# A change to a kernel

A Trainium2 kernel in raw Bass. Each change is traced through the code before it is run; then its result is given, and at the end why.

## The inputs

From the reference program:

~~~python
kernel_name = 'mk_decoder_postln_d2_seqx_r8_0d206c'
~~~

The reference program's inputs, by name, type and shape:

~~~text
x: float32 [2, 512, 128]
ctx_768: float32 [2, 32, 96]
mask_BxS2_bk0: bool [2, 32]
mask_BxS_bf1: bool [2, 512]
mask_BxS2_bf1: bool [2, 32]
L0_attn_W_in: float32 [512, 128]
L0_attn_conv_w: float32 [256, 1, 4]
L0_attn_conv_b: float32 [256]
L0_attn_W_gates: float32 [512, 256]
L0_attn_b_gates: float32 [512]
L0_attn_forget_base: float32 [256]
L0_attn_W_out: float32 [128, 256]
L0_attn_gamma1: float32 [128]
L0_attn_gamma2: float32 [128]
L0_attn_W_grow: float32 [512, 128]
L0_attn_W_shrink: float32 [128, 256]
L0_xattn_W_q: float32 [128, 512]
L0_xattn_W_k: float32 [96, 512]
L0_xattn_W_v: float32 [96, 512]
L0_xattn_W_o: float32 [512, 128]
L0_xattn_b_o: float32 [128]
L0_ffn_w_ln1: float32 [128]
L0_ffn_w_ln2: float32 [128]
L0_ffn_W_kvd: float32 [128, 32]
L0_ffn_W_qd: float32 [128, 32]
L0_ffn_W_ku: float32 [32, 64]
L0_ffn_W_qu: float32 [32, 64]
L0_ffn_W_vu: float32 [32, 128]
L0_ffn_W_ropeq: float32 [32, 64]
L0_ffn_W_ropek: float32 [128, 64]
L0_ffn_W_o: float32 [128, 128]
L0_ffn_Wg_s: float32 [128, 128]
L0_ffn_Wu_s: float32 [128, 128]
L0_ffn_Wd_s: float32 [128, 128]
L0_ffn_Wg_r: float32 [7, 128, 128]
L0_ffn_Wu_r: float32 [7, 128, 128]
L0_ffn_Wd_r: float32 [7, 128, 128]
L0_ffn_W_router: float32 [128, 7]
L0_ffn_routing_bias: float32 [7]
L1_attn_A: float32 [128, 16]
L1_attn_Wd: float32 [128, 128]
L1_attn_bd: float32 [128]
L1_attn_Wb: float32 [16, 128]
L1_attn_bb: float32 [16]
L1_attn_Wc: float32 [16, 128]
L1_attn_bc: float32 [16]
L1_xattn_Wq: float32 [128, 128]
L1_xattn_Wk: float32 [96, 128]
L1_xattn_Wv: float32 [96, 128]
L1_xattn_W_film_in: float32 [128, 256]
L1_xattn_b_film_in: float32 [256]
L1_xattn_W_film_out: float32 [128, 256]
L1_xattn_b_film_out: float32 [256]
L1_xattn_g_norm_in: float32 [128]
L1_xattn_b_norm_in: float32 [128]
L1_xattn_g_norm_out: float32 [128]
L1_xattn_b_norm_out: float32 [128]
L1_xattn_g_ffn: float32 [128]
L1_xattn_b_ffn: float32 [128]
L1_xattn_W1: float32 [128, 512]
L1_xattn_b1: float32 [512]
L1_xattn_W2: float32 [512, 128]
L1_xattn_b2: float32 [128]
L1_xattn_log_dt: float32 [128]
L1_xattn_A_re: float32 [128, 64]
L1_xattn_A_im: float32 [128, 64]
L1_xattn_C_re: float32 [128, 64]
L1_xattn_C_im: float32 [128, 64]
L1_xattn_D_skip: float32 [128]
L1_xattn_mod_gate: float32 []
L1_ffn_gate_w: float32 [8, 128]
L1_ffn_wg: float32 [8, 128, 176]
L1_ffn_wu: float32 [8, 128, 176]
L1_ffn_wd: float32 [8, 176, 128]
L1_ffn_swg: float32 [128, 352]
L1_ffn_swu: float32 [128, 352]
L1_ffn_swd: float32 [352, 128]
~~~

## The kernel

This version passes the check below. Parts that the changes do not touch are left out, as marked.

~~~python
import math
from contextlib import ExitStack
import concourse.bass as bass
import numpy as np
from concourse import mybir
F32 = mybir.dt.float32
BF16 = mybir.dt.bfloat16
U8 = mybir.dt.uint8
U32 = mybir.dt.uint32
ALU = mybir.AluOpType
ACT = mybir.ActivationFunctionType
X = mybir.AxisListType.X
B, T, D = 2, 512, 128
NT = T // 128
J = 32
CD = 96
H0, H1 = 8, 4
NH, HD = 16, 8
E0, E1 = 7, 8
U0 = E0 + 1
SH0 = 1
I1 = 176
SH1 = -(-2 * I1 // 128)
RB1 = E1 * I1 // 128
UB1 = SH1 + RB1
NS = 16
PA, PB_ = 16, 32
NF = 512
NFB = NF // 128
BIG = 2.0 ** 100
TWO_PI = 6.283184
ROUND = 1.5 * 2.0 ** 23
PRODUCTS = 6
ZROWS = 21
MROWS = PRODUCTS * HD + ZROWS
KROWS = MROWS + 3
def _ln(t):
    return [f"{t}.sq", f"{t}.l", f"{t}.r"]
_U = list(range(U0))
_N = list(range(NS))
_K = list(range(UB1))
PAIRS = range(NH // 2)
GROUPS, UNITS = NH // 4, 10
STAGE_ENDS = {3: 0, 7: 1, 9: 2}
PV_LAG, YC_LAG, YT_LAG = 2, 12, 14
def attention_events(n):
    out = []
    g, r = divmod(n - PV_LAG, UNITS)
    if g >= 0 and r in STAGE_ENDS:
        out.append(("pv", g, STAGE_ENDS[r]))
    g, r = divmod(n - YT_LAG, UNITS)
    if 0 <= g < GROUPS and r == 0:
        out.append(("yT", g, 0))
    return out
def unit_steps(k, units, shared, p):
    out = []
    if k < units:
        out += [f"{p}g{k}", f"{p}u{k}"]
        if k == shared:
            out += [f"{p}wt"]
        if k >= shared:
            out += [f"{p}w{k}"]
    return out + ([f"{p}d{k}"] if k else [])
LAG = YT_LAG - UNITS + 1
_ATT_PE = [x for n in range(GROUPS * UNITS + LAG)
           for x in ([f"su{n}"] if n < GROUPS * UNITS else [])
           + [f"pv{g}.{i}" if kind == "pv" else f"yT{g}" for kind, g, i in attention_events(n)]]
_ATT_ACT = [x for n in range(GROUPS * UNITS + LAG)
            for x in ([f"su{n}"] if n < GROUPS * UNITS else []) + ([f"yc{(n - YC_LAG) // UNITS}"]
                                                                   if n >= YC_LAG and (n - YC_LAG) % UNITS == 0 else [])]
SPLIT = ["kk", "qq", "kr", "qr", "kl", "ql"]
STEPS = {
    "pe": [
        "h1.ss", "z0", "z1", "z2", "z3", "g0", "g1", "g2", "g3", "rg", "h4.ss", "gr0", "gr1", "gr2", "gr3", "shr",
        "ln1.c", "ln1.v", "xa.s0", "xa.s1", "xa.t0", "xa.t1", "xa.o", "ln2.c", "ln2.v",
        "m1.ss", "lat", "kf", "q0", "q1", "v",
# ... lines 77 to 85 left out
    "act": [
        "h1.sq", "h1.l", "h1.r", "cv0", "cv1", "gg0", "gg1", "tf0", "tf1", "ti0", "ti1",
        "al0", "al1", "sa0", "sa1", "lb0", "lb1", "hb0", "hb1", "h4.sq", "h4.l", "h4.r", "gm0", "gm1", *_ln("ln1"),
        "xa.e0", "xa.e1", "xa.a0", "xa.a1", *_ln("ln2"), "m1.sq", "m1.l", "m1.n", "m1.m", "m1.r", "lat",
        "kh", "qh", "km", "qm", "v", "nmt", *_ATT_ACT, "yt",
        "f1.sq", "f1.l", "f1.n", "f1.m", "f1.r", *[x for u in _U for x in [f"sl{u}"] + ["wt"] * (u == SH0)], *_ln("ln3"),
        "bc", "ab", "ex", "sp", *[f"{n}{i}" for i in _N for n in ("aa", "bb")], *_ln("ln4"),
        *_ln("lni"), "xb.e", "lni.g", "xb.a", "s0", "s1", "s2", "s3", "xit", *_ln("lnf"), "lnf.g",
        "u0", "u1", "u2", "u3", *_ln("lno"), "lno.g", *_ln("ln5"), *[x for k in _K for x in [f"el{k}"] + ["wt1"] * (k == SH1)],
# ... lines 95 to 111 left out
_HALF = (0, 1)
STEPS_W = {
    "pe": ["kv", "m0", "v0", "k1", "m1", "f0", "f1", "kp", "kt", "kf0", "kf1",
           *[f"xf{c}{i}" for c in _HALF for i in _HALF]],
    "act": ["fb.a", "fb.e", "fb.l", "dt", "th", "sh", "sy", "kv0", "kv", "s1", "s2", "eP",
            "eQ", "sQ", "kp", "kl", "rt", "kf0", "kf1", "rt1"],
    "dve": ["km", "kb0", "kb1", "tm", *[f"z{i}" for i in range(1, 10)], *[f"a{i}" for i in range(1, 7)],
            "r1", "q1", "r2", "q2", "rQ0", "qQ0", "m0a", "m0b", "rQ1", "qQ1", "v0", "k1", "vr",
            "m1", "VF0", "VF1", "P",
# ... lines 121 to 127 left out
def steps_of(engine, lane):
    if lane == "w":
        return STEPS_W[engine]
    left_out = SPLIT if (engine, lane) in (("dve", 1), ("pool", 0)) else ()
    return [n for n in STEPS[engine] if n not in left_out]
def layouts():
    groups = {
# ... lines 135 to 140 left out
        "win": [("Win", 512)],
        "xa0": [("Wk", 512), ("Wv", 512), ("WqT", 512), ("Wo", 512), ("ctx", B * J)],
        "sq": [("Cm", 128), ("ones", 128), ("id", 128)],
        "mla": [("lat", 64), ("kx", 128), ("kr", 128), ("ks", 128), ("q", 128), ("qs", 128), ("v", 128), ("o", 128),
# ... lines 145 to 148 left out
        "s4d": [("Are", 128), ("Aim", 128), ("Cre", 128), ("Cim", 128), ("ldt", 128), ("lb", PB_), ("la", PA)],
        "dft": [("F", NT * 2 * NF), ("G", 2 * NF // 128 * T)],
        "ffn1": [("g", 128 * UB1), ("u", 128 * UB1), ("d", 128 * UB1)],
        "bf": [("id", 128), ("mS", 128), ("mT", 128), ("one", 128)],
        "sel0": [("s", 128 * E0)],
        "selA": [("s", 128 * 2 * NS)],
        "sel1": [("s", 128 * RB1)],
    }
    out = {}
    for g, items in groups.items():
        at, d = 0, {}
        for name, n in items:
            d[name] = (at, n)
            at += n
        out[g] = (d, at)
    return out
BF_GROUPS = ("bf", "sel0", "selA", "sel1")
def build(nc, dram, out):
    lay = layouts()
    with ExitStack() as ctx:
        def sb(name, shape, dt=F32):
            return ctx.enter_context(nc.sbuf_tensor(name, shape, dt))
        lanes = (0, 1, "w")
        sems = {(e, l): ctx.enter_context(nc.semaphore(f"{e}_steps_{l}")) for e in STEPS for l in lanes}
        order = {(e, l): steps_of(e, l) for e in STEPS for l in lanes}
        place = {k: {n: i + 1 for i, n in enumerate(v)} for k, v in order.items()}
        for k, v in order.items():
            assert len(place[k]) == len(v), k
        said = {k: 0 for k in order}
        def done(engine, lane, name):
            k = (engine, lane)
            assert place[k][name] == said[k] + 1, (k, name, "expected", order[k][said[k]])
            said[k] += 1
            return sems[k], 1
        def after(engine, lane, name):
            return sems[engine, lane], place[engine, lane][name]
        def splitter(b):
            return ("dve", "pool")[b]
        loads = {n: ctx.enter_context(nc.semaphore(f"load_{n}")) for n in
                 ["x0", "x1", "vec", "win", "hawk", "xa0", "sq", "mla", "moe0", "late", "s4d", "dft", "ffn1", "bf", "sel0",
                  "selA", "sel1", "km", "kr", "tm"]}
        stack = {(w, b): ctx.enter_context(nc.semaphore(f"stack_{w}{b}")) for w in "kqm" for b in range(B)}
        kshuf = ctx.enter_context(nc.semaphore("kernel_rows_moved"))
        stored = ctx.enter_context(nc.semaphore("stored"))
        PS = ctx.enter_context(nc.psum_tensor("PS", [128, 8, T], F32))
        RA = sb("RA", [128, lay["win"][1] + lay["hawk"][1] + lay["xa0"][1]])
        RR = sb("RR", [128, 16384])
        AR = [sb(f"AR{b}", [128, 16, T]) for b in range(B)]
        def flat(b, i, j):
            return AR[b][:, i:j, :].rearrange("p a t -> p (a t)")
        tiles = {}
        for g, (d, n) in lay.items():
            if g == "hawk":
                tiles[g] = RA[:, 0:n]
            elif g == "xa0":
                tiles[g] = RA[:, lay["hawk"][1]:lay["hawk"][1] + n]
            elif g == "win":
                at = lay["hawk"][1] + lay["xa0"][1]
                tiles[g] = RA[:, at:at + n]
            elif g == "moe0":
                tiles[g] = RA[:, 0:n]
            elif g == "sel0":
                at = lay["moe0"][1] + 1
                tiles[g] = RA[:, at:at + n // 2]
            elif g == "dft":
                tiles[g] = RR[:, 0:n]
            elif g == "ffn1":
                tiles[g] = RR[:, 8192:8192 + n]
            elif g == "selA":
                tiles[g] = RR[:, 13600:13600 + n // 2]
            elif g == "sel1":
                tiles[g] = RR[:, 15648:15648 + n // 2]
            elif g == "s4d":
                tiles[g] = flat(1, 14, 16)[:, 0:n]
            else:
                tiles[g] = sb(f"W_{g}", [128, n // (2 if g in BF_GROUPS else 1)])[:, :]
        def w(group, name, a=0, n=None):
            c, full = lay[group][0][name]
            t = tiles[group].bitcast(BF16) if group in BF_GROUPS else tiles[group]
            return t[:, c + a:c + a + (full if n is None else n)]
        def vec(name, i=0):
            return w("vec", name, i, 1)
        Xin = [sb(f"x_in{b}", [128, T]) for b in range(B)]
        kmask_w, krow_w, tmask_w = (sb("kmask", [128, B * H0 * J // 4], U32), sb("krow", [1, B * (H0 + H1) * J // 4], U32),
                                    sb("tmask", [128, B * NT // 4], U32))
# ... lines 234 to 242 left out
        VF = sb("VF", [128, B, 512])
# ... lines 244 to 246 left out
        stats = sb("stats", [128, B * 1024])
        parts48 = sb("parts", [128, B, NT, 48], BF16)
        spb = [parts48[:, b] for b in range(B)]
        wT = [sb(f"wT{b}", [48, T], BF16) for b in range(B)]
        Vaug = [sb(f"Vaug{b}", [128, NT, NH, HD + 1]) for b in range(B)]
        KL = sb("KL", [128, NT, 128])
        Kf = sb("Kf", [128, 2, NFB, 128])
        QT = RR[:, 0:4096].rearrange("p (d l) -> p d l", l=PB_)
        PT = RR[:, 4096:6144].rearrange("p (d l) -> p d l", l=PA)
        Ksb = RR[:, 6144:7168]
        Kdl = RR[:, 7168:7680]
        KV = [[RR[:, (2 * b + i) * 4096:(2 * b + i + 1) * 4096].bitcast(BF16).rearrange("p (h t) -> p h t", h=NH)
               for b in range(B)] for i in range(2)]
        Kst, Qst = KV
        P = [AR[s_][:, 11 + i, :] for s_ in range(2) for i in range(5)]
        XT = flat(0, 11, 13).rearrange("p (j b d) -> p j b d", j=NT, b=B)
        Yf = flat(1, 11, 15).rearrange("p (c f n) -> p c f n", c=2, f=NFB)
        Zt = flat(0, 13, 15).rearrange("p (c n) -> p c n", c=2)
        def A(b, i):
            return AR[b][:, i, :]
        def S(b, c, n):
            return stats[:, 1024 * b + c:1024 * b + c + n]
        def routing(c, n):
            return stats[:, c:c + n]
        def dct(i):
            return flat(1, 11, 14)[:, 128 * i:128 * i + 128]
        def tb(name):
            at, l = {"tQ": (6144, PB_), "rQ": (10240, PB_), "p1": (12288, PA), "p2": (14336, PA)}[name]
            n = 64 if name == "rQ" else 128
            return RR[:, at:at + n * l].rearrange("p (d l) -> p d l", l=l)
        def bank(i):
            return PS[:, i, :]
        def own(b, i):
            return PS[:, 4 * b + i, :]
        def grid(ap, k):
            return ap.rearrange("p (a k) -> p a k", k=k)
        def over(ap, shape, at):
            return ap.unsqueeze(at).to_broadcast(shape)
        half = [[flat(b, 8, 11)[:, 256 * i:256 * i + 256].bitcast(BF16) for i in range(6)] for b in range(B)]
        KP = [half[b][0:3] for b in range(B)]
        QP = [half[b][3:6] for b in range(B)]
        def split(engine, tt, b):
            engine.wait_ge(*after("dve", b, "q2"))
            tt(A(b, 5), A(b, 5), A(b, 6), ALU.add, (b, "kk"))
            tt(A(b, 4), A(b, 4), A(b, 1), ALU.add, (b, "qq"))
            engine.wait_ge(*after("act", b, "kh"))
            tt(A(b, 6), A(b, 5), KP[b][0], ALU.subtract, (b, "kr"))
            engine.wait_ge(*after("act", b, "qh"))
            tt(A(b, 1), A(b, 4), QP[b][0], ALU.subtract, (b, "qr"))
            engine.wait_ge(*after("act", b, "km"))
            tt(KP[b][2], A(b, 6), KP[b][1], ALU.subtract, (b, "kl"))
            engine.wait_ge(*after("act", b, "qm"))
            tt(QP[b][2], A(b, 1), QP[b][1], ALU.subtract, (b, "ql"))
        M1_BANKS = (3, 6, 7, 1)
        block = ctx.enter_context(nc.Block())
        @block.sync
        def _(sp):
            def load(name, dst, src=None):
                sp.dma_start(dst, dram[name] if src is None else src).then_inc(loads[name], 16)
            load("x0", Xin[0][:, :], dram["x"][:, 0:T])
            load("sq", tiles["sq"])
            load("vec", tiles["vec"])
            load("win", tiles["win"])
            load("x1", Xin[1][:, :], dram["x"][:, T:2 * T])
            load("s4d", tiles["s4d"])
            load("km", kmask_w[:, :])
            load("kr", krow_w[:, :])
            load("tm", tmask_w[:, :])
            load("xa0", tiles["xa0"])
            load("hawk", tiles["hawk"])
            load("late", tiles["late"])
            load("bf", tiles["bf"])
            load("mla", tiles["mla"])
            def parts(b, part):
                for which, dst, src, rows in (("k", Kst[b], KP[b], "hmhlhm"), ("q", Qst[b], QP[b], "hhmhlm")):
                    sp.wait_ge(*(after(splitter(b), b, f"{which}l") if part == "l"
                                 else after("act", b, f"{which}{part}")))
                    for c in range(PRODUCTS):
                        if rows[c] == part:
                            sp.dma_start(dst[c * HD:(c + 1) * HD, :, :], src["hml".index(part)])\
                                .then_inc(stack[which, b], 16)
            sp.wait_ge(*after("act", "w", "kp"))
            for a in range(PA):
                sp.dma_start(Kdl[:, PB_ * a:PB_ * a + PB_],
                             Ksb[a:128:32, :].rearrange("p (d l) -> p d l", l=PB_)).then_inc(kshuf, 16)
            for b in range(B):
                sp.wait_ge(*after("pe", "w", "kt"))
                if b == 0:
                    for q in range(B):
                        sp.dma_start(RR[PRODUCTS * HD:KROWS, 8192 * q:8192 * q + 4096], dram["ones"])\
                            .then_inc(stack["k", q], 16)
                        sp.dma_start(RR[PRODUCTS * HD:MROWS, 8192 * q + 4096:8192 * q + 8192],
                                     dram["ones"][0:ZROWS, :]).then_inc(stack["q", q], 16)
                for part in "hml":
                    parts(b, part)
            for b in range(B):
                sp.wait_ge(*after("pe", b, "xa.o"))
            load("moe0", tiles["moe0"])
            load("sel0", tiles["sel0"])
            for b in range(B):
                sp.wait_ge(*after("act", b, "nmt"))
                sp.dma_start(Qst[b][MROWS:KROWS, :, :], wT[b][:, :]).then_inc(stack["m", b], 16)
            for b in range(B):
                sp.wait_ge(*after("pe", b, f"su{GROUPS * UNITS - 1}"))
            load("selA", tiles["selA"])
            load("dft", tiles["dft"])
            load("ffn1", tiles["ffn1"])
            load("sel1", tiles["sel1"])
            for b in range(B):
                sp.wait_ge(*after("dve", b, "X6"))
                sp.dma_start(out[:, b * T:(b + 1) * T], Xin[b][:, :]).then_inc(stored, 16)
            sp.wait_ge(stored, 16 * B)
        @block.tensor
        def _(pe):
            mm, tr = nc.tensor.matmul, nc.tensor.transpose
            def layernorm(t, ready, i=0):
                for b in range(B):
                    pe.wait_ge(*after("dve", b, ready))
                    mm(own(b, i), w("sq", "Cm"), A(b, 0), start=True, stop=True).then_inc(*done("pe", b, f"{t}.c"))
                mean_squares(t, i + 1)
            def mean_squares(t, i):
                for b in range(B):
                    pe.wait_ge(*after("act", b, f"{t}.sq"))
                    mm(own(b, i), w("sq", "ones"), A(b, 1), start=True, stop=True).then_inc(*done("pe", b, f"{t}.v"))
            def squares(b, t, i):
                pe.wait_ge(*after("act", b, f"{t}.sq"))
                mm(own(b, i), w("sq", "ones"), A(b, 1), start=True, stop=True).then_inc(*done("pe", b, f"{t}.ss"))
            def kernel_products():
                pe.wait_ge(*after("dve", "w", "P"))
                pe.wait_ge(*after("pool", "w", "Q"))
                for i in range(32):
                    for q in range(4):
                        d = 32 * q + i
                        last = mm(bank(2 + i // 16)[32 * q:32 * q + PA, PB_ * (i % 16):PB_ * (i % 16) + PB_],
                                  PT[:, d, :], QT[:, d, :], start=True, stop=True)
                last.then_inc(*done("pe", "w", "kp"))
            ctxT = w("xa0", "ctx")
            pe.wait_ge(loads["sq"], 16)
            for b in range(B):
# ... lines 386 to 458 left out
            for b in range(B):
                for k in range(2):
                    pe.wait_ge(*after("dve", b, f"hm{k}"))
                    last = mm(own(b, 0), w("hawk", "Wsh", 128 * k, 128), A(b, 3 + k), start=(k == 0), stop=(k == 1))
                last.then_inc(*done("pe", b, "shr"))
# ... lines 464 to 497 left out
            for b in range(B):
                squares(b, "m1", 0)
            pe.wait_ge(*after("act", "w", "kl"))
            for b in range(B):
                pe.wait_ge(*after("dve", b, "xm"))
# ... lines 503 to 516 left out
                last.then_inc(*done("pe", b, "v"))
            def blocks(ap, which):
                step = which[-1] - which[0]
                return grid(ap, 128)[:, which[0]:which[-1] + 1:step or 1, :]
            def max_unit(b, pair, u):
                hs = (2 * pair, 2 * pair + 1)
                n = 5 * pair + "ABCDE".index(u)
                ring = bank(n % 3)
                if n >= 3:
                    pe.wait_ge(*after("dve", b, f"mx{(n - 3) // 5}.{'ABCDE'[(n - 3) % 5]}"))
                elif b:
                    pe.wait_ge(*after("dve", 0, f"mx{NH // 2 - 1}.E"))
                    if n == 0:
                        pe.wait_ge(*after("act", 0, "nmt"))
                segs = {"A": [(hs[0], 3, 0)], "B": [(hs[0], 2, 0), (hs[0], 0, 384)],
                        "C": [(hs[1], 3, 0)], "D": [(hs[1], 2, 0), (hs[1], 0, 384)],
                        "E": [(hs[0], 1, 0), (hs[1], 1, 256)]}[u]
                for h, qt, c in segs:
                    n_ = 128 * (qt + 1)
                    mm(ring[:, c:c + n_], Qst[b][0:MROWS, h, 128 * qt:128 * qt + 128], Kst[b][0:MROWS, h, 0:n_],
                       start=(qt, c) == segs[0][1:], stop=False)
                masked = {"A": [3], "B": [2, 3], "C": [3], "D": [2, 3], "E": [1, 3]}[u]
                last = mm(blocks(ring, masked), w("bf", "id"), over(w("bf", "mS"), [128, len(masked), 128], 1),
                          start=False, stop=True)
                last.then_inc(*done("pe", b, f"mx{pair}.{u}"))
            def stream(i):
                b, n = divmod(i, GROUPS * UNITS)
                if b < B:
                    g, r_ = divmod(n, UNITS)
                    if i == 0:
                        pe.wait_ge(stack["m", 0], 16)
                    if n == 0 and b:
                        pe.wait_ge(stack["m", 1], 16)
                    if i >= 3:
                        bb, m = divmod(i - 3, GROUPS * UNITS)
                        pe.wait_ge(*after("act", bb, f"su{m}"))
                    segs = ([(r_, 0, 0)] if r_ < 4 else [(r_ - 4, 1, 0), (r_ - 4, 3, 384)] if r_ < 8 else
                            [(2 * (r_ - 8), 2, 0), (2 * (r_ - 8) + 1, 2, 256)])
                    for j, kb, c in segs:
                        n_ = T - 128 * kb
                        o = bank(3 + i % 3)[:, c:c + n_]
                        h = 4 * g + j
                        mm(o, Kst[b][0:KROWS, h, 128 * kb:128 * kb + 128], Qst[b][0:KROWS, h, 128 * kb:T],
                           start=(c == 0), stop=False)
                    masked = [c // 128 for _, _, c in segs]
                    last = mm(blocks(bank(3 + i % 3), masked), w("bf", "id"),
                              over(w("bf", "mT"), [128, len(masked), 128], 1), start=False, stop=True)
                    last.then_inc(*done("pe", b, f"su{n}"))
                for lane in ((b, n), (b - 1, n + GROUPS * UNITS)):
                    if 0 <= lane[0] < B and (lane[1] < GROUPS * UNITS + LAG):
                        for kind, g, stage in attention_events(lane[1]):
                            (values if kind == "pv" else turn_values)(lane[0], g, stage)
            def values(b, g, stage):
                pe.wait_ge(*after("act", b, f"su{g * UNITS + {0: 3, 1: 7, 2: 9}[stage]}"))
                if stage == 0 and (g or b):
                    pe.wait_ge(*after("act", *((b, f"yc{g - 1}") if g else (b - 1, f"yc{GROUPS - 1}"))))
                for kb in ((0,), (1, 3), (2,))[stage]:
                    for j in range(4):
                        n_ = T - 128 * kb
                        u, c = {0: (j, 0), 1: (4 + j, 0), 3: (4 + j, 384), 2: (8 + j // 2, 256 * (j % 2))}[kb]
                        last = mm(bank(6)[32 * j:32 * j + HD + 1, 128 * kb:T], Vaug[b][:, kb, 4 * g + j, :],
                                  P[u][:, c:c + n_], start=(kb == 0), stop=(kb == 2))
                last.then_inc(*done("pe", b, f"pv{g}.{stage}"))
            def turn_values(b, g, _):
                pe.wait_ge(*after("act", b, f"yc{g}"))
                if g or b:
                    pe.wait_ge(*after("dve", *((b, f"y{g - 1}") if g else (b - 1, f"y{GROUPS - 1}"))))
                for t in range(NT):
                    last = tr(bank(7)[:, 128 * t:128 * t + 128], A(b, 6)[:, 128 * t:128 * t + 128], w("sq", "id"))
                last.then_inc(*done("pe", b, f"yT{g}"))
            def minus_max(b):
                pe.wait_ge(*after("dve", b, "nl"))
                for i in range(NT):
                    last = tr(bank(0).bitcast(BF16)[0:48, 128 * i:128 * i + 128], spb[b][:, i, :], w("bf", "id"))
                last.then_inc(*done("pe", b, "nmt"))
            def attention_out(b):
                pe.wait_ge(*after("dve", b, f"y{GROUPS - 1}"))
                for i in range(NT):
                    last = tr(own(b, 0)[:, 128 * i:128 * i + 128], A(b, 4)[:, 128 * i:128 * i + 128], w("sq", "id"))
                last.then_inc(*done("pe", b, "yt"))
            def project_out(b):
                pe.wait_ge(*after("act", b, "yt"))
                mm(own(b, 1), w("mla", "o"), A(b, 5), start=True, stop=True).then_inc(*done("pe", b, "mo"))
            pe.wait_ge(*after("act", 0, "v"))
            pe.wait_ge(*after("dve", 0, "q2"))
            pe.wait_ge(stack["k", 0], 16 * (PRODUCTS + 1))
            pe.wait_ge(stack["q", 0], 16 * (PRODUCTS + 1))
            for pair in PAIRS:
                for u in "ABCDE":
                    max_unit(0, pair, u)
            minus_max(0)
            pe.wait_ge(*after("act", 1, "v"))
            pe.wait_ge(*after("dve", 1, "q2"))
            pe.wait_ge(stack["k", 1], 16 * (PRODUCTS + 1))
            pe.wait_ge(stack["q", 1], 16 * (PRODUCTS + 1))
            total = GROUPS * UNITS
            for k in range(5 * NH // 2):
                max_unit(1, k // 5, "ABCDE"[k % 5])
                if k >= 6:
                    stream(k - 6)
            for i in range(total - 6, total - 2):
                stream(i)
            minus_max(1)
            def route(b, r, group, name, n, i):
                for t in range(NT):
                    last = mm(own(b, i)[:, n * t:n * t + n], A(b, 2)[:, 128 * t:128 * t + 128], w(group, name),
                              start=True, stop=True)
                last.then_inc(*done("pe", b, r))
            for i in range(total - 2, 2 * total + LAG):
                stream(i)
                if i == total + 14:
                    pe.wait_ge(*after("act", 1, "nmt"))
                    attention_out(0)
                if i == total + 17:
                    project_out(0)
                if i == total + 22:
                    squares(0, "f1", 0)
                if i == total + 35:
                    pe.wait_ge(loads["moe0"], 16)
                    pe.wait_ge(*after("dve", 0, "xf"))
                    route(0, "rt", "moe0", "r", E0, 2)
            attention_out(1)
            project_out(1)
            def turn_weights(b, name, ready, n, i):
                pe.wait_ge(*after("dve", "w", ready))
                for t in range(NT):
                    last = tr(own(b, i).bitcast(BF16)[0:n, 128 * t:128 * t + 128], spb[b][:, t, 0:n], w("bf", "id"))
                last.then_inc(*done("pe", b, name))
            def unit(b, k, units, shared, group, sel, e, x, p, silu, up, weighted, wl, wt):
                if k < units:
                    if k:
                        pe.wait_ge(*after("act", b, f"{silu}{k - 1}"))
                    mm(own(b, 0), w(group, "g", 128 * k, 128), x, start=True, stop=True)\
                        .then_inc(*done("pe", b, f"{p}g{k}"))
                    if k:
                        pe.wait_ge(*after("dve", b, f"{up}{k - 1}"))
                    mm(own(b, 1), w(group, "u", 128 * k, 128), x, start=True, stop=True)\
# ... lines 654 to 662 left out
                if k:
                    j = k - 1
                    pe.wait_ge(*after("dve", b, f"{weighted if j >= shared else up}{j}"))
                    mm(own(b, 3), w(group, "d", 128 * j, 128), A(b, 6 + j % 2), start=(j == 0), stop=(k == units))\
                        .then_inc(*done("pe", b, f"{p}d{k}"))
            def first_unit(b, k):
                unit(b, k, U0, SH0, "moe0", "sel0", E0, A(b, 2), "f", "sl", "hu", "hw", "wl", "wt")
# ... lines 670 to 715 left out
            def forward(o, c, f, rhs):
                for j in range(NT):
                    last = mm(o, w("dft", "F", 1024 * j + 512 * c + 128 * f, 128), rhs(j), start=(j == 0),
                              stop=(j == NT - 1))
                return last
# ... lines 721 to 784 left out
            def second_unit(b, k):
                unit(b, k, UB1, SH1, "ffn1", "sel1", E1, Xin[b][:, :], "e", "el", "eu", "ew", "wl1", "wt1")
# ... lines 787 to 801 left out
        def _(act):
            def f(out_, in_, func, step, bias=0.0, scale=1.0):
                nc.scalar.activation(out_, in_, func, bias=bias, scale=scale).then_inc(*done("act", *step))
            def layernorm(t, i=0):
                for b in range(B):
                    act.wait_ge(*after("pe", b, f"{t}.c"))
                    f(A(b, 1), own(b, i), ACT.Square, (b, f"{t}.sq"))
                for b in range(B):
                    act.wait_ge(*after("pe", b, f"{t}.v"))
                    f(A(b, 7), own(b, i + 1), ACT.Ln, (b, f"{t}.l"), scale=1.0 / D, bias=vec("eps"))
                    act.wait_ge(*after("act", b, f"{t}.l"))
                    f(A(b, 7), A(b, 7), ACT.Exp, (b, f"{t}.r"), scale=-0.5)
            def root_mean_square(t, i):
                for b in range(B):
                    act.wait_ge(*after("pe", b, f"{t}.ss"))
                    f(A(b, 7), own(b, i), ACT.Ln, (b, f"{t}.l"), scale=1.0 / D)
                    act.wait_ge(*after("act", b, f"{t}.l"))
                    f(A(b, 7), A(b, 7), ACT.Exp, (b, f"{t}.r"), scale=-0.5)
            def root_plus_eps(b, t, step):
                if step == "l":
                    act.wait_ge(*after("pe", b, f"{t}.ss"))
                    f(A(b, 7), own(b, 0), ACT.Ln, (b, f"{t}.l"), scale=1.0 / D)
                elif step == "n":
                    act.wait_ge(*after("act", b, f"{t}.l"))
                    f(A(b, 7), A(b, 7), ACT.Exp, (b, f"{t}.n"), scale=0.5)
                elif step == "m":
                    act.wait_ge(*after("act", b, f"{t}.n"))
                    f(A(b, 7), A(b, 7), ACT.Ln, (b, f"{t}.m"), bias=vec("eps"))
                else:
                    act.wait_ge(*after("act", b, f"{t}.m"))
                    f(A(b, 7), A(b, 7), ACT.Exp, (b, f"{t}.r"), scale=-1.0)
            def table(name):
                nc.scalar.preload_act_table_set(
                    {"exp": "natural_log_exp_and_others", "gelu": "gelu_and_others", "silu": "silu_and_others"}[name])
# ... lines 836 to 920 left out
            act.wait_ge(*after("pe", "w", "kt"))
            f(KL[:, :, :].rearrange("p j d -> p (j d)"), bank(3), ACT.Copy, ("w", "kl"))
            for b in range(B):
                for step in "lnmr":
                    root_plus_eps(b, "m1", step)
            for b in range(B):
                act.wait_ge(*after("pe", b, "lat"))
                f(A(b, 3)[0:64, :], own(b, 1)[0:64, :], ACT.Copy, (b, "lat"))
            for b in range(B):
                for whole, rest, parts, n in (("kk", "kr", KP[b], "k"), ("qq", "qr", QP[b], "q")):
                    act.wait_ge(*after(splitter(b), b, whole))
                    f(parts[0], A(b, {"k": 5, "q": 4}[n]), ACT.Copy, (b, f"{n}h"))
                for whole, rest, parts, n in (("kk", "kr", KP[b], "k"), ("qq", "qr", QP[b], "q")):
                    act.wait_ge(*after(splitter(b), b, rest))
                    f(parts[1], A(b, {"k": 6, "q": 1}[n]), ACT.Copy, (b, f"{n}m"))
                act.wait_ge(*after("pe", b, "v"))
                act.wait_ge(*after("pool", "w", f"va{b}"))
                f(Vaug[b][:, :, :, 0:HD], own(b, 3).rearrange("p (i h d) -> p i h d", i=NT, d=HD), ACT.Copy, (b, "v"))
            def parts_of_max(b):
                act.wait_ge(*after("pe", b, "nmt"))
                f(wT[b][0:48, :], bank(0).bitcast(BF16)[0:48, 0:T], ACT.Copy, (b, "nmt"))
            def stream(i):
                b, n = divmod(i, GROUPS * UNITS)
                if b < B:
                    act.wait_ge(*after("pe", b, f"su{n}"))
                    g, r_ = divmod(n, UNITS)
                    if g or b:
                        stage = 0 if r_ < 4 else 1 if r_ < 8 else 2
                        act.wait_ge(*after("pe", *((b, f"pv{g - 1}.{stage}") if g
                                                   else (b - 1, f"pv{GROUPS - 1}.{stage}"))))
                    f(P[r_], bank(3 + i % 3), ACT.Exp, (b, f"su{n}"))
                for lane, m in ((b, n - YC_LAG), (b - 1, n - YC_LAG + GROUPS * UNITS)):
                    if 0 <= lane < B and m % UNITS == 0 and 0 <= m < GROUPS * UNITS:
                        sums(lane, m // UNITS)
            def sums(b, g):
                act.wait_ge(*after("pe", b, f"pv{g}.2"))
                if g:
                    act.wait_ge(*after("pe", b, f"yT{g - 1}"))
                f(A(b, 6), bank(6), ACT.Copy, (b, f"yc{g}"))
# ... lines 960 to 964 left out
            def attention_out(b):
                act.wait_ge(*after("pe", b, "yt"))
                f(A(b, 5), own(b, 0), ACT.Copy, (b, "yt"))
            def squared(b):
                act.wait_ge(*after("dve", b, "x2a"))
                f(A(b, 1), A(b, 3), ACT.Square, (b, "f1.sq"))
# ... lines 971 to 979 left out
            squared(1)
            for step in "lnmr":
                root_plus_eps(1, "f1", step)
            for b in range(B):
                act.wait_ge(*after("dve", b, "lg"))
            f(routing(64, B * NT * E0), routing(0, B * NT * E0), ACT.Exp, ("w", "rt"), scale=-1.0)
            table("silu")
            def gates(units, shared, p, silu, up, wt, e):
                for k in range(units):
                    for b in range(B):
                        act.wait_ge(*after("pe", b, f"{p}g{k}"))
                        if k >= 2:
                            act.wait_ge(*after("dve", b, f"{up}{k - 2}"))
                        f(A(b, 4 + k % 2), own(b, 0), ACT.Silu, (b, f"{silu}{k}"))
                        if k == shared:
                            act.wait_ge(*after("pe", b, f"{p}wt"))
                            f(wT[b][0:3 * e, :], own(b, 2).bitcast(BF16)[0:3 * e, 0:T], ACT.Copy, (b, wt))
# ... lines 997 to 999 left out
            def scan_input(b, name):
# ... lines 1001 to 1006 left out
                elif name == "ex":
                    act.wait_ge(*after("act", b, "ab"))
                    f(A(b, 7), A(b, 7), ACT.Exp, (b, "ex"), scale=-1.0)
                else:
                    act.wait_ge(*after("act", b, "ex"))
                    f(A(b, 7), A(b, 7), ACT.Ln, (b, "sp"), bias=vec("one"))
            for b, name in ((0, "bc"), (0, "ab"), (0, "ex"), (1, "bc"), (0, "sp"), (1, "ab"), (1, "ex"), (1, "sp")):
                scan_input(b, name)
            for i in range(NS):
# ... lines 1016 to 1023 left out
            layernorm("ln4")
            def affine(b, t, src, dst, g, off):
                act.wait_ge(*after("dve", b, f"{t}.x"))
                f(A(b, dst), A(b, src), ACT.Identity, (b, f"{t}.g"), scale=vec(g), bias=vec(off))
            layernorm("lni")
            for b in range(B):
# ... lines 1030 to 1040 left out
            for b in range(B):
                for o, to in enumerate((4, 5, 6, 8)):
                    act.wait_ge(*after("pe", b, f"fl{o}"))
                    f(A(b, to), own(b, o), ACT.Identity, (b, f"s{o}"), bias=bfilm[:, o:o + 1])
            for b in range(B):
                act.wait_ge(*after("pe", b, "xit"))
# ... lines 1047 to 1068 left out
        def _(dve):
            def tt(out_, a, b_, op, step):
                nc.vector.tensor_tensor(out_, a, b_, op).then_inc(*done("dve", *step))
            def ts(out_, a, s1, s2, op0, op1, step):
                nc.vector.tensor_scalar(out_, a, s1, s2, op0, op1).then_inc(*done("dve", *step))
            def stt(out_, a, s1, b_, op0, op1, step):
                nc.vector.scalar_tensor_tensor(out_, a, s1, b_, op0, op1).then_inc(*done("dve", *step))
            def red(out_, a, op, step):
                nc.vector.tensor_reduce(out_, a, X, op).then_inc(*done("dve", *step))
            def inv(out_, a, step):
                nc.vector.reciprocal(out_, a).then_inc(*done("dve", *step))
            def mine(lane, name):
                dve.wait_ge(*after("dve", lane, name))
            def normed(b, t, name, i, x=None):
                dve.wait_ge(*after("act", b, f"{t}.r"))
                tt(Xin[b][:, :], own(b, i), A(b, 7), ALU.mult, (b, name))
            for n in ("km", "kr", "tm"):
                dve.wait_ge(loads[n], 16)
            nc.vector.tensor_copy(kmaskf, kmask).then_inc(*done("dve", "w", "km"))
            nc.vector.tensor_copy(krowb[:, :], krow).then_inc(*done("dve", "w", "kb0"))
            mine("w", "kb0")
# ... lines 1090 to 1092 left out
            def chain(prefix, op, *a):
                link[0] += 1
                op(*a, ("w", f"{prefix}{link[0]}"))
                mine("w", f"{prefix}{link[0]}")
# ... lines 1097 to 1113 left out
            chain("a", inv, dct(11), dct(11))
            def turns(t_, to, r_, ph, names):
                ts(r_, t_, vec(ph), ROUND, ALU.add, ALU.add, ("w", names[0]))
                mine("w", names[0])
                stt(to, r_, ROUND, t_, ALU.subtract, ALU.subtract, ("w", names[1]))
            dve.wait_ge(*after("act", "w", "sy"))
            chain("a", ts, dct(8), dct(3), -1.0, 1.0, ALU.mult, ALU.add)
            chain("a", inv, dct(8), dct(8))
            for b in range(B):
                for tap in (2, 1, 0):
                    for k in range(2):
                        if tap == 2:
                            dve.wait_ge(*after("act", b, f"cv{k}"))
                        else:
                            mine(b, f"cw{k}.{tap + 1}")
                        n = T - (3 - tap)
# ... lines 1130 to 1138 left out
            def turns_q(c):
                d = slice(64 * c, 64 * c + 64)
                turns(tb("tQ")[:, d, :], tb("tQ")[:, d, :], tb("rQ"), "phq", (f"rQ{c}", f"qQ{c}"))
            turns_q(0)
            mine("w", "km")
            dve.wait_ge(*after("pe", "w", "m0"))
            for par in range(2):
# ... lines 1146 to 1165 left out
            for c in range(B):
                last = nc.vector.tensor_copy(Vrep[:, 128 * c:128 * c + 128].rearrange("p (h g) -> p h g", g=J),
                                             over(bank(2)[:, 64 + J * c:64 + J * c + J], [128, H1, J], 1))
            last.then_inc(*done("dve", "w", "vr"))
            dve.wait_ge(*after("pe", "w", "m1"))
# ... lines 1171 to 1200 left out
            for b in range(B):
                for k in range(2):
                    dve.wait_ge(*after("act", b, f"gm{k}"))
                    dve.wait_ge(*after("pe", b, f"gr{2 + k}"))
                    tt(A(b, 3 + k), own(b, 2 + k), A(b, 3 + k), ALU.mult, (b, f"hm{k}"))
            for b in range(B):
                dve.wait_ge(*after("pe", b, "shr"))
# ... lines 1208 to 1210 left out
            for b in range(B):
                for p in range(2):
                    dve.wait_ge(*after("pe", b, f"xa.s{p}"))
                    red(S(b, 16 * p, 16), grid(own(b, p), J), ALU.max, (b, f"xa.m{p}"))
                    mine(b, f"xa.m{p}")
                    tt(grid(A(b, 2 + p), J), grid(own(b, p), J), over(S(b, 16 * p, 16), [128, 16, J], 2),
                       ALU.subtract, (b, f"xa.d{p}"))
            for b in range(B):
                for p in range(2):
# ... lines 1220 to 1223 left out
                    mine(b, f"xa.i{p}")
                    tt(grid(A(b, 2 + p), J), grid(A(b, 2 + p), J), over(S(b, 32 + 16 * p, 16), [128, 16, J], 2),
                       ALU.mult, (b, f"xa.p{p}"))
            for b in range(B):
# ... lines 1228 to 1243 left out
            def maxima(b, pair):
                h = 2 * pair
                m = S(b, 64, NT * NH).rearrange("p (t h) -> p t h", h=NH)
                for i, u in enumerate("ABCDE"):
                    ring = bank((5 * pair + i) % 3)
# ... lines 1249 to 1252 left out
                    elif u in "BD":
                        nc.vector.tensor_reduce(m[:, 2, hh:hh + 1], ring[:, 0:384], X, ALU.max)
                        red(m[:, 0, hh:hh + 1], ring[:, 384:512], ALU.max, (b, f"mx{pair}.{u}"))
                    else:
                        red(m[:, 1, h:h + 2], grid(ring, 256), ALU.max, (b, f"mx{pair}.{u}"))
            def split_max(b):
                mine(b, f"mx{NH // 2 - 1}.E")
                m = S(b, 64, NT * NH).rearrange("p (t h) -> p t h", h=NH)
                res = S(b, 128, NT * NH).rearrange("p (t h) -> p t h", h=NH)
                hi, mid, lo = (spb[b][:, :, NH * c:NH * c + NH] for c in range(3))
                ts(hi, m, -1.0, None, ALU.mult, ALU.bypass, (b, "nh"))
                mine(b, "nh")
                stt(res, m, -1.0, hi, ALU.mult, ALU.subtract, (b, "nr"))
                mine(b, "nr")
                nc.vector.tensor_copy(mid, res).then_inc(*done("dve", b, "nm"))
                mine(b, "nm")
                tt(lo, res, mid, ALU.subtract, (b, "nl"))
            def attended(b, g):
                dve.wait_ge(*after("pe", b, f"yT{g}"))
                o = bank(7).rearrange("p (t j e) -> p t j e", t=NT, e=32)
                r_ = S(b, 192 + 16 * g, 16).rearrange("p (t j) -> p t j", t=NT)
                inv(r_.unsqueeze(3), o[:, :, :, HD:HD + 1], (b, f"ri{g}"))
                mine(b, f"ri{g}")
                y = A(b, 4).rearrange("p (t g j d) -> p g t j d", t=NT, g=GROUPS, d=HD)[:, g]
                tt(y, o[:, :, :, 0:HD], r_.unsqueeze(3).to_broadcast([128, NT, 4, HD]), ALU.mult, (b, f"y{g}"))
            def attention_out(b):
                dve.wait_ge(*after("pe", b, "mo"))
                tt(A(b, 3), own(b, 1), Xin[b][:, :], ALU.add, (b, "x2a"))
                mine(b, "x2a")
                tt(A(b, 9), A(b, 3), Xin[b][:, :], ALU.add, (b, "x2x"))
            def normed_input(b):
                dve.wait_ge(*after("act", b, "f1.r"))
                stt(A(b, 2), A(b, 3), vec("wl2"), A(b, 7), ALU.mult, ALU.mult, (b, "xf"))
            def logits(b):
                dve.wait_ge(*after("pe", b, "rt"))
                tt(routing(NT * E0 * b, NT * E0), own(b, 2)[:, 0:NT * E0], w("vec", "rb"), ALU.add, (b, "lg"))
# ... lines 1289 to 1306 left out
            def pick(p, e, tri, t, guard, between):
# ... lines 1308 to 1346 left out
                tt(lo, grid(wr, e), mid, ALU.subtract, ("w", f"wl{t}"))
            def experts(first, last_, shared, p, s, up, weighted):
                for k in range(first, last_):
                    for b in range(B):
                        dve.wait_ge(*after("act", b, f"{s}{k}"))
                        dve.wait_ge(*after("pe", b, f"{p}u{k}"))
                        if k >= 2:
                            dve.wait_ge(*after("pe", b, f"{p}d{k - 1}"))
                        tt(A(b, 6 + k % 2), own(b, 1), A(b, 4 + k % 2), ALU.mult, (b, f"{up}{k}"))
                        if k >= shared:
                            dve.wait_ge(*after("pe", b, f"{p}w{k}"))
                            mine(b, f"{up}{k}")
                            tt(A(b, 6 + k % 2), own(b, 2), A(b, 6 + k % 2), ALU.mult, (b, f"{weighted}{k}"))
# ... lines 1360 to 1374 left out
            def parts_bc(b, n):
                return A(b, 3)[:, 0:256].bitcast(BF16)[0:n, :]
            def upper(b):
                dve.wait_ge(*after("act", b, "bc"))
                nc.vector.tensor_copy(parts_bc(b, 96), A(b, 2)[0:96, :]).then_inc(*done("dve", b, "bh"))
            def rest(b):
                mine(b, "bh")
                tt(A(b, 5)[0:64, :], A(b, 2)[0:64, :], parts_bc(b, 64), ALU.subtract, (b, "br"))
            def positive(b):
                dve.wait_ge(*after("pe", b, "de"))
                dve.wait_ge(*after("act", b, "ab"))
                ts(A(b, 8), own(b, 1), vec("bd"), 0.0, ALU.add, ALU.max, (b, "rl"))
            def middle(b):
                mine(b, "br")
                nc.vector.tensor_copy(parts_bc(b, 64), A(b, 5)[0:64, :]).then_inc(*done("dve", b, "bm"))
            def lower(b):
                mine(b, "bm")
                tt(parts_bc(b, 32), A(b, 5)[0:32, :], parts_bc(b, 32), ALU.subtract, (b, "bl"))
            def step_size(b):
                dve.wait_ge(*after("act", b, "sp"))
                mine(b, "rl")
                tt(A(b, 8), A(b, 8), A(b, 7), ALU.add, (b, "dl"))
# ... lines 1397 to 1449 left out
            for h in range(2):
                Kh = [Kf[:, c, 2 * h:2 * h + 2, :].unsqueeze(2).to_broadcast([128, 2, B, 128]) for c in range(2)]
                Xh = [bank(4 * h + 2 * c).rearrange("p (f b d) -> p f b d", f=2, b=B) for c in range(2)]
                Y = [Yf[:, c, 2 * h:2 * h + 2, :] for c in range(2)]
                Y4 = [y.rearrange("p f (b d) -> p f b d", b=B) for y in Y]
                Z4 = [Zt[:, c, :].rearrange("p (f b d) -> p f b d", f=2, b=B) for c in range(2)]
                Z = [Zt[:, c, :].rearrange("p (f n) -> p f n", f=2) for c in range(2)]
# ... lines 1457 to 1516 left out
        def _(pool):
            def tt(out_, a, b_, op, step):
                nc.gpsimd.tensor_tensor(out_, a, b_, op).then_inc(*done("pool", *step))
            def ts(out_, a, s1, s2, op0, op1, step):
                nc.gpsimd.tensor_scalar(out_, a, s1, s2, op0, op1).then_inc(*done("pool", *step))
            def mine(lane, name):
                pool.wait_ge(*after("pool", lane, name))
# ... lines 1524 to 1537 left out
            def spread(i, l):
                return dct(i).unsqueeze(2).to_broadcast([128, 128, l])
            def lags(name, l):
                return w("s4d", name).unsqueeze(1).to_broadcast([128, 128, l])
# ... lines 1542 to 1547 left out
            def chain(out_, a, b_, op):
                link[0] += 1
                if b_ is None:
                    ts(out_, a, op, None, ALU.mult, ALU.bypass, ("w", f"dc{link[0]}"))
                else:
                    tt(out_, a, b_, op, ("w", f"dc{link[0]}"))
                mine("w", f"dc{link[0]}")
# ... lines 1555 to 1599 left out
def lay_out(i):
# ... lines 1601 to 1603 left out
    def bf16_words(table):
        return (np.ascontiguousarray(table, f4).view(np.uint32) >> 16).astype(np.uint16).view(f4)
    def pack(group, parts):
        d, n = lay[group]
        out = np.zeros((128, n), f4)
        assert set(parts) == set(d), (group, set(parts) ^ set(d))
        for name, v in parts.items():
            c, m = d[name]
            r0, v = v if isinstance(v, tuple) else (0, v)
            v = np.asarray(v).reshape(v.shape[0], -1)
            assert v.shape[1] == m and v.dtype == f4, (group, name, v.shape, m, v.dtype)
            out[r0:r0 + v.shape[0], c:c + m] = v
        return bf16_words(out) if group in BF_GROUPS else out
    def cols(v):
        return v.reshape(-1, 128).T
    def rows(v):
        return v.reshape(-1, 128, v.shape[1]).transpose(1, 0, 2).reshape(128, -1)
    def full(v, n=1):
        return np.broadcast_to(np.asarray(v, f4).reshape(1, -1), (128, n)).astype(f4)
    def halves(x, y):
        return np.repeat(np.array([x, y], f4), 64)[:, None]
    def tri(e):
        return full(np.tril(np.ones((e, e), f4), -1), e * e)
# ... lines 1627 to 1629 left out
    out["vec"] = pack("vec", {
# ... lines 1631 to 1634 left out
        "bd": cols(a["L1_attn_bd"]), "bBC": np.tile(bbc, 3)[:, None], "gni": cols(a["L1_xattn_g_norm_in"]),
# ... lines 1636 to 1643 left out
        "rb": full(np.tile(a["L0_ffn_routing_bias"], NT), NT * E0), "tri0": tri(E0), "tri1": tri(E1)})
# ... lines 1645 to 1679 left out
    def experts(shared, routed):
        return np.concatenate([shared, routed.transpose(1, 0, 2).reshape(128, -1)], 1)
# ... lines 1682 to 1685 left out
    out["late"] = pack("late", {
        "Wd": a["L1_attn_Wd"].T, "WBC": np.tile(wbc, (1, 3)), "WqT": a["L1_xattn_Wq"].T, "Wk": a["L1_xattn_Wk"],
        "Wv": a["L1_xattn_Wv"], "film": np.concatenate([a["L1_xattn_W_film_in"], a["L1_xattn_W_film_out"]], 1),
        "W1": a["L1_xattn_W1"], "W2": rows(a["L1_xattn_W2"]), "gate": a["L1_ffn_gate_w"].T})
    twice = {k: np.tile(a[f"L1_xattn_{v}"].T, (2, 1)) for k, v in
# ... lines 1691 to 1694 left out
    F = np.concatenate([np.cos(theta), -np.sin(theta)], 1).astype(f4)
    G = (np.concatenate([np.cos(theta.T), -np.sin(theta.T)]) * (2 * 2 / (2 * T))).astype(f4)
    out["dft"] = pack("dft", {"F": rows(F), "G": rows(G)})
    def padded(v, axis):
        z = np.zeros([128 * SH1 - 2 * I1 if k == axis else n for k, n in enumerate(v.shape)], f4)
        return np.concatenate([v, z], axis)
# ... lines 1701 to 1707 left out
    out["sel0"] = pack("sel0", {"s": np.tile(np.repeat(np.eye(E0, dtype=f4), 128, 1), (3, 1))})
    out["selA"] = pack("selA", {"s": np.tile(np.repeat(np.eye(2 * NS, dtype=f4), 128, 1), (3, 1))})
    out["sel1"] = pack("sel1", {"s": np.tile(np.repeat(np.eye(E1, dtype=f4), I1, 1), (3, 1))})
    out["ones"] = bf16_words(np.repeat(np.array([0] * ZROWS + [1] * 3, f4)[:, None], NH * T, 1))
    def heads(m, h):
        return np.repeat(m.reshape(B, 1, J), h, 1).reshape(1, -1)
# ... lines 1714 to 1721 left out
def kernel(**inputs):
    import concourse.bacc as bacc
    from concourse.bass_utils import run_bass_kernel_spmd as run
    arrays = lay_out(inputs)
    nc = bacc.Bacc("TRN2", target_bir_lowering=False, num_devices=1)
    dram = {n: nc.dram_tensor(f"in_{n}", v.shape, mybir.dt.from_np(v.dtype), kind="ExternalInput").ap()
            for n, v in arrays.items()}
    out = nc.dram_tensor("out", (D, B * T), F32, kind="ExternalOutput").ap()
    build(nc, dram, out)
    r = run(nc, [{f"in_{n}": v for n, v in arrays.items()}], core_ids=[0])
    return np.ascontiguousarray(r.results[0]["out"].T).reshape(B, T, D)
~~~

## The check

Each version is built for the chip and then run in the instruction-level simulator with its race detector on. The run must end, and the outputs must be finite and agree with the reference within bounds. A version can fail by a data race, a semaphore race, a deadlock, NaN or inf, wrong values, a read of memory that it has not written, or a refusal by the build. The simulator fills memory that was never written with NaN and refuses most reads of bytes that still belong to an earlier tile.

## Change 1, to the kernel above

~~~diff
--- before.py
+++ after.py
@@ -31,6 +31,7 @@
 TWO_PI = 6.283184
 ROUND = 1.5 * 2.0 ** 23
 PRODUCTS = 6
+STACK_DMAS = 3
 ZROWS = 21
 MROWS = PRODUCTS * HD + ZROWS
 KROWS = MROWS + 3
@@ -188,6 +189,10 @@
                  ["x0", "x1", "vec", "win", "hawk", "xa0", "sq", "mla", "moe0", "late", "s4d", "dft", "ffn1", "bf", "sel0",
                   "selA", "sel1", "km", "kr", "tm"]}
         stack = {(w, b): ctx.enter_context(nc.semaphore(f"stack_{w}{b}")) for w in "kqm" for b in range(B)}
+        draft = {(w, b, i): ctx.enter_context(nc.semaphore(f"draft_{w}{b}{i}")) for w in "kq" for b in range(B)
+                 for i in ("hm", "l")}
+        dblock = {(w, b): nc.dram_tensor(f"draft_{w}{b}", (PRODUCTS, HD * NH * T), BF16, kind="Internal").ap()
+                  for w in "kq" for b in range(B)}
         kshuf = ctx.enter_context(nc.semaphore("kernel_rows_moved"))
         stored = ctx.enter_context(nc.semaphore("stored"))
         PS = ctx.enter_context(nc.psum_tensor("PS", [128, 8, T], F32))
@@ -317,14 +322,30 @@
             load("late", tiles["late"])
             load("bf", tiles["bf"])
             load("mla", tiles["mla"])
-            def parts(b, part):
-                for which, dst, src, rows in (("k", Kst[b], KP[b], "hmhlhm"), ("q", Qst[b], QP[b], "hhmhlm")):
-                    sp.wait_ge(*(after(splitter(b), b, f"{which}l") if part == "l"
-                                 else after("act", b, f"{which}{part}")))
-                    for c in range(PRODUCTS):
-                        if rows[c] == part:
-                            sp.dma_start(dst[c * HD:(c + 1) * HD, :, :], src["hml".index(part)])\
-                                .then_inc(stack[which, b], 16)
+            def staged(which, b, part, at, step):
+                src = {"k": KP, "q": QP}[which][b]["hml".index(part)]
+                n = len(range(*at))
+                place = dblock[which, b][at[0]:at[1]:at[2], :].rearrange("c (p t) -> p c t", t=T)
+                sp.wait_ge(*step)
+                sp.dma_start(place, over(src, [128, n, T], 1))\
+                    .then_inc(draft[which, b, "l" if part == "l" else "hm"], 16)
+            def stacked(which, b, first, last, signal, landed):
+                sp.wait_ge(draft[which, b, signal], 16 * landed)
+                rows_ = dblock[which, b][first:last, :].rearrange("c (d n) -> (c d) n", d=HD)
+                to = {"k": Kst, "q": Qst}[which][b][first * HD:last * HD, :, :]
+                sp.dma_start(to.rearrange("r h t -> r (h t)"), rows_).then_inc(stack[which, b], 16)
+            def parts(b):
+                staged("k", b, "h", (0, 6, 2), after("act", b, "kh"))
+                staged("q", b, "h", (0, 2, 1), after("act", b, "qh"))
+                staged("q", b, "h", (5, 6, 1), after("act", b, "qh"))
+                staged("k", b, "m", (1, 5, 2), after("act", b, "km"))
+                staged("q", b, "m", (2, 4, 1), after("act", b, "qm"))
+                staged("k", b, "l", (5, 6, 1), after(splitter(b), b, "kl"))
+                staged("q", b, "l", (4, 5, 1), after(splitter(b), b, "ql"))
+                stacked("k", b, 0, 4, "hm", 2)
+                stacked("q", b, 0, 4, "hm", 3)
+                stacked("k", b, 4, 6, "l", 1)
+                stacked("q", b, 4, 6, "l", 1)
             sp.wait_ge(*after("act", "w", "kp"))
             for a in range(PA):
                 sp.dma_start(Kdl[:, PB_ * a:PB_ * a + PB_],
@@ -337,8 +358,7 @@
                             .then_inc(stack["k", q], 16)
                         sp.dma_start(RR[PRODUCTS * HD:MROWS, 8192 * q + 4096:8192 * q + 8192],
                                      dram["ones"][0:ZROWS, :]).then_inc(stack["q", q], 16)
-                for part in "hml":
-                    parts(b, part)
+                parts(b)
             for b in range(B):
                 sp.wait_ge(*after("pe", b, "xa.o"))
             load("moe0", tiles["moe0"])
@@ -599,16 +619,16 @@
                 mm(own(b, 1), w("mla", "o"), A(b, 5), start=True, stop=True).then_inc(*done("pe", b, "mo"))
             pe.wait_ge(*after("act", 0, "v"))
             pe.wait_ge(*after("dve", 0, "q2"))
-            pe.wait_ge(stack["k", 0], 16 * (PRODUCTS + 1))
-            pe.wait_ge(stack["q", 0], 16 * (PRODUCTS + 1))
+            pe.wait_ge(stack["k", 0], 16 * STACK_DMAS)
+            pe.wait_ge(stack["q", 0], 16 * STACK_DMAS)
             for pair in PAIRS:
                 for u in "ABCDE":
                     max_unit(0, pair, u)
             minus_max(0)
             pe.wait_ge(*after("act", 1, "v"))
             pe.wait_ge(*after("dve", 1, "q2"))
-            pe.wait_ge(stack["k", 1], 16 * (PRODUCTS + 1))
-            pe.wait_ge(stack["q", 1], 16 * (PRODUCTS + 1))
+            pe.wait_ge(stack["k", 1], 16 * STACK_DMAS)
+            pe.wait_ge(stack["q", 1], 16 * STACK_DMAS)
             total = GROUPS * UNITS
             for k in range(5 * NH // 2):
                 max_unit(1, k // 5, "ABCDE"[k % 5])
~~~

### Trace

1. Hunks in order.
 - Constants: `STACK_DMAS = 3` is added.
 - Declarations: eight semaphores `draft[w, b, "hm"|"l"]` and four Internal DRAM tensors `dblock[w, b]` of shape (6, 65536) bf16 (HD·NH·T = 8·16·512).
 - Sync block: `parts(b, part)` becomes `staged` (SBUF `KP`/`QP` to DRAM), `stacked` (DRAM to rows of `Kst`/`Qst` in `RR`) and a new `parts(b)` with 7 + 4 DMAs.
 - Loop: three calls per lane become one `parts(b)`.
 - Tensor block: four waits on `stack` go from 16·7 to `16 * STACK_DMAS` = 48.

2. Names and counts. `kind="Internal"` tensors are called `draft_k0` and so on, and semaphores `draft_k0hm`, `draft_k0l`, so the strings are distinct. Printed semaphores: 12 step, 20 load, 6 stack, 2 others, 40 in all; 8 more give 48. The Trainium skill's overview page gives 256 per NeuronCore. Inside `staged` a local called `place` is assigned. Does it shadow the dictionary that `after` reads? `after` closes over `place` of `build`, while the assignment is local to `staged`, and `after(...)` is evaluated by the caller anyway. No effect.

3. Which product rows exist? The old K pattern was "hmhlhm" and Q "hhmhlm", giving pairs hh, mh, hm, lh, hl, mm. New K: `(0, 6, 2)` puts h in 0, 2, 4; `(1, 5, 2)` puts m in 1, 3 (range(1,5,2) has two members); l in 5. K is h m h m h l. New Q: h in 0, 1 and in 5; m in 2, 3; l in 4. Q is h h m m l h. Pairs by row: hh, mh, hm, mm, hl, lh. This is the same set of six, permuted. Both contractions, `Qst[b][0:MROWS...]` with `Kst[b][0:MROWS...]` and the stream form with `KROWS`, sum over rows, so only rounding order moves. All six slots of each block are written once.

4. Shape of a staged DMA. `dblock[0:6:2, :]` is [3, 65536]; "c (p t) -> p c t" with t=512 gives p=128, shape [128, 3, 512], strides 512, 131072, 1. The source `KP[b][0]` is 256 words bitcast to [128, 512] bf16, and `over(src, [128, n, T], 1)` gives [128, 3, 512] with a zero step in the middle. Middle case, k-m: n=2, dst [128, 2, 512] starting at slot 1. Last case, q-l: `(4, 5, 1)`, n=1, dst [128, 1, 512]. Is a repeated source allowed? The Trainium skill's DMA page says that a source may repeat, and only the destination must name each element once. The destination strides are disjoint. Dim 0 of the SBUF side is the partition and later steps stay inside the row. No cast occurs, bf16 to bf16, so the SP queue is legal. Runs are 1024 bytes, and no engine is near 65,535 descriptors.

5. Is the element map unchanged? The old DMA wrote a [128, 512] source to `dst[8, 16, 512]` in flat order: partition p = 16·d + h goes to row d, head h. Now slot c holds p at offset 512·p. `stacked` views it as "c (d n) -> (c d) n", d=8, n=8192: row 8c+d, column 512·h+t, offset 8192·d + 512·h + t = 512·(16d+h)+t. Identical. The merge (c d) is sound because c has stride 65536 = 8·8192. For first, last = 0, 4 the source is [32, 8192] and the destination rows 0:32; for 4, 6 it is [16, 8192], rows 32:48. `to.rearrange("r h t -> r (h t)")` merges h stride 512 with t stride 1, 8192 bf16 = 4096 words, exactly one quarter of `RR`. Ones rows start at 48 and are untouched.

6. Can a stacked read precede a staged write? A queue does not order a DMA's read after an earlier DMA's write, so here only the waits count. `stacked("k", b, 0, 4, "hm", 2)` waits 32; exactly two DMAs (k-h, k-m) increment `draft["k", b, "hm"]`, so 32 is the full total and slots 0 to 3 have landed. `stacked("q", ..., "hm", 3)` waits 48; q-h twice and q-m once make 48. `stacked("k", b, 4, 6, "l", 1)` waits only for slot 5, but slot 4 (h) is under hm, and the same sequencer has already passed that wait. Likewise for q: slot 4 is l, slot 5 is the separate h write, under the earlier wait of 48.

7. Could a wait be met by a mix of increments? The DMA page warns about two in-flight DMAs sharing a semaphore when an intermediate value is waited for. Here every wait is on the final total, which needs all sixteen increments of every DMA. Lanes have separate semaphores.

8. `stack` counts. For each b, `stack["k", b]` gets one ones DMA plus two stacked DMAs: 48. `stack["q", b]` gets the same: 48. `STACK_DMAS` 3 matches. The ones DMAs for both lanes are issued in the b == 0 pass. `stack["m", b]` is unchanged at 16. The printed lines show no other wait on `stack` k or q.

9. Are the sources complete when staged? `staged` waits for act `kh`, `qh`, `km`, `qm` and the splitter's `kl`, `ql`; these are the steps writing `KP`/`QP` 0, 1, 2, as `f(parts[0], ...)`, `f(parts[1], ...)` and `tt(KP[b][2], ...)` show. Q slot 5 repeats the `qh` wait, harmlessly.

10. Are the sources released in time? `KP`/`QP` lie in A(b,8) to A(b,10); `x2x` later writes A(b,9). Formerly the tensor wait on `stack` covered the reads directly. Now the read completes, raises `draft`, SP waits for it, then issues the stacked DMA that raises `stack`; all four draft groups of a lane are waited before its last stacked DMA, and PE waits for both totals. A(b,9) follows PE `mo`, which follows those. The chain is closed.

11. Overwrites of `RR`. Stacked DMAs come later in SP order than `after("pe", "w", "kt")`, the same gate as the old DMAs. Their bytes, rows 0:48, are disjoint from the ones rows. The later reloads `dft`, `ffn1`, `selA`, `sel1` wait for the last `su` of both lanes, after PE's `stack` waits.

12. Can SP now block a cycle? In `parts(0)` SP waits on dblock raised by DMAs it has already issued, whose engine steps were waited already. Lane 1 then waits on act and Pool steps; the printed act splitting loop waits on the splitter, PE `v` and Pool `va`, none of them on lane 1's stack. The order kh, qh, km, qm, kl, ql is the old one. Nothing circular.

13. Weighing. No fault found. The riskiest access is the read of slots 4 and 5 under a wait naming only "l"; it is closed by the preceding `sp.wait_ge(draft[...], 16 * landed)` for "hm" in the same program order. The remaining risk is a left-out wait on a `stack` count or a builder rule on the Internal tensors. The forecast is a pass.

Verdict before the run: it passes the check (chance of passing: 91 in 100).

### Result

The version passed the check. It also gave the right result on a Trainium2 chip.

## Why change 1 passed

A near version failed with a semaphore race:

~~~text
SemaphoreRace: SP (I-103) waits for semaphore $138 draft_k0 >= 32, which can be met by SP (I-89) (incremented it to 16), SP (I-95) (incremented it to 32) and also by SP (I-95) (incremented it to 32), SP (I-99) (incremented it to 48): on hardware the wait may pass after either.
~~~

From that version to this one:

~~~diff
--- before.py
+++ after.py
@@ -190,5 +190,6 @@
                   "selA", "sel1", "km", "kr", "tm"]}
         stack = {(w, b): ctx.enter_context(nc.semaphore(f"stack_{w}{b}")) for w in "kqm" for b in range(B)}
-        draft = {(w, b): ctx.enter_context(nc.semaphore(f"draft_{w}{b}")) for w in "kq" for b in range(B)}
+        draft = {(w, b, i): ctx.enter_context(nc.semaphore(f"draft_{w}{b}{i}")) for w in "kq" for b in range(B)
+                 for i in ("hm", "l")}
         dblock = {(w, b): nc.dram_tensor(f"draft_{w}{b}", (PRODUCTS, HD * NH * T), BF16, kind="Internal").ap()
                   for w in "kq" for b in range(B)}
@@ -327,7 +328,8 @@
                 place = dblock[which, b][at[0]:at[1]:at[2], :].rearrange("c (p t) -> p c t", t=T)
                 sp.wait_ge(*step)
-                sp.dma_start(place, over(src, [128, n, T], 1)).then_inc(draft[which, b], 16)
-            def stacked(which, b, first, last, landed):
-                sp.wait_ge(draft[which, b], 16 * landed)
+                sp.dma_start(place, over(src, [128, n, T], 1))\
+                    .then_inc(draft[which, b, "l" if part == "l" else "hm"], 16)
+            def stacked(which, b, first, last, signal, landed):
+                sp.wait_ge(draft[which, b, signal], 16 * landed)
                 rows_ = dblock[which, b][first:last, :].rearrange("c (d n) -> (c d) n", d=HD)
                 to = {"k": Kst, "q": Qst}[which][b][first * HD:last * HD, :, :]
@@ -341,8 +343,8 @@
                 staged("k", b, "l", (5, 6, 1), after(splitter(b), b, "kl"))
                 staged("q", b, "l", (4, 5, 1), after(splitter(b), b, "ql"))
-                stacked("k", b, 0, 4, 2)
-                stacked("q", b, 0, 4, 3)
-                stacked("k", b, 4, 6, 3)
-                stacked("q", b, 4, 6, 4)
+                stacked("k", b, 0, 4, "hm", 2)
+                stacked("q", b, 0, 4, "hm", 3)
+                stacked("k", b, 4, 6, "l", 1)
+                stacked("q", b, 4, 6, "l", 1)
             sp.wait_ge(*after("act", "w", "kp"))
             for a in range(PA):
~~~

`stacked("k", b, 0, 4, "hm", 2)` reads slots 0 to 3 of the DRAM block, written by the h DMA (0, 2, 4) and the m DMA (1, 3). The l DMA (slot 5) is issued before that wait.

In the near version all three raised `draft["k", b]` and the wait was `>= 32`. The message names it: I-103 waits for `draft_k0 >= 32`, and I-89, I-95 and I-99 increment the semaphore to 16, 32 and 48. By issue order these are likely the h, m and l DMAs. The l DMA's increments could stand in for an unfinished one, so slots 0 to 3 might not have landed.

The new version sends l to its own semaphore with `draft[which, b, "l" if part == "l" else "hm"]`. On "hm", k gets two DMAs and waits 32; q gets three and waits 48. Each "l" gets one and waits 16. Every wait is now the full total. Slot 4 of k and slot 5 of q, both h, are covered by the earlier "hm" waits on SP.

The deciding rule is in the message, and the Trainium skill's DMA page has it too: DMAs in flight on one semaphore can meet a wait below their total in different ways.

The trace in hindsight. Step 7 decided it: "every wait is on the final total", with step 6 giving the counts 32, 48 and 16. Recounted against the `staged` calls, these hold, as do the 48 for each `stack` and the six product pairs. Step 12 writes that SP waits on `dblock`, which is the DRAM tensor; the waits are on the `draft` semaphores. Step 13 ranks the read of slots 4 and 5 under "l" as riskiest; the near version's message names the `>= 32` wait ahead of the slots 0 to 3 read, which steps 6 and 7 close. The pass settles the doubt left about a builder rule on the Internal tensors; the chip run agreed too. Step 12 rests partly on left-out lines for what the other engines wait on.

To carry over. When several DMAs increment one semaphore, check that each increment that a `wait_ge` does not count is ordered after the wait or after the increments that it counts; an uncounted DMA whose increments are ordered after neither needs its own semaphore, such an order, or a wait raised to the full total.
